# A change to a kernel

A Trainium2 kernel in raw Bass. Each change is traced through the code before it is run; then its result is given, and at the end why.

## The kernel

This version passes the check below. Parts that the changes do not touch are left out, as marked.

~~~python
from contextlib import ExitStack
from dataclasses import dataclass
import concourse.bass as bass
from concourse import mybir
F32 = mybir.dt.float32
BF16 = mybir.dt.bfloat16
I32 = mybir.dt.int32
U32 = mybir.dt.uint32
ALU = mybir.AluOpType
ACT = mybir.ActivationFunctionType
AX = mybir.AxisListType.X
P = 128
C = 128
BATCH = 2
SEQ = 1024
TOK = BATCH * SEQ
TILES = TOK // P
CHUNK = 512
CT = CHUNK // P
STEPS = TOK // CHUNK
HALVES = SEQ // CHUNK
# ... lines 22 to 24 left out
HEADS_A = 16
N_A = C // HEADS_A
DECAY = 64
MIX = 32
HEADS_B = 16
D_B = 64
PAIRS = HEADS_B * D_B // P
LEVELS = 5
QK = 3 * CHUNK
TILES_B = QK // P
EXPERTS = 32
INNER = 256
WROW = 2 * INNER + INNER // P * C
SLOT_ROWS = 32
SLOTS = 96
SIDE = P // SLOT_ROWS
# ... lines 41 to 43 left out
HALF_TILES = TILES // 2
TABLE = EXPERTS * HALF_TILES
WARM_FIRST, WARM_BETWEEN = 2, 1
assert SLOTS >= TOK // SLOT_ROWS + EXPERTS - 1 and RUNS % 8 == 0
CONST = {}
# ... lines 49 to 67 left out
def hybrid_block(nc, w, out):
    with ExitStack() as ctx:
        def sb(name, shape, dt=F32):
# ... lines 71 to 73 left out
        psum = ctx.enter_context(nc.psum_tensor("psum", [P, 8 * 512], F32))
        bank = [psum[:, i * 512:i * 512 + 512] for i in range(8)]
# ... lines 76 to 80 left out
        shared_up = sb("shared_up", [P, 2 * INNER])
        shared_down = sb("shared_down", [P, INNER // P * C])
        zeros = sb("zeros", [P, C])
        place_col = sb("place_col", [P, 2])
# ... lines 85 to 90 left out
        stat = sb("stat", [P, 4 * CT])
# ... lines 92 to 98 left out
        def constant(name):
            at, width = CONST[name]
            return const[:, at:at + width]
        ident = constant("ident")
# ... lines 103 to 110 left out
        dve_chain, act_chain, pool_chain = sem("dve_chain"), sem("act_chain"), sem("pool_chain")
# ... lines 112 to 168 left out
        def after(eng, signal, count):
            if count > 0:
                eng.wait_ge(signal, count)
        def turned(columns):
            return columns.rearrange("p (h q j) -> p j q h", q=2, j=4)
        def a_pe(pe):
# ... lines 175 to 263 left out
            def project_y(c):
                pe.wait_ge(s["yn_copied"], c + 1)
                pe.wait_ge(s["diag"], min(c + 2, STEPS))
                after(pe, s["added"], c)
                if c == 0:
                    pe.wait_ge(loaded_turned, TURNED_LOADS * 16)
                for t in range(CT):
                    i = pe.matmul(OB[:, t * C:t * C + C], a_ynt[:, t * P:t * P + P], wo_turned, start=True, stop=True)
                i.then_inc(s["o"], 1)
# ... lines 273 to 303 left out
            def keep_busy_last(n):
                pe.wait_ge(s["kv"], N_A * STEPS)
                for _ in range(n):
                    pe.matmul(WIDE[2][:, :], ident, wrkvo, start=True, stop=True)
            for c in range(STEPS + 1):
                now, next_, later_, back = c < STEPS, c + 1 < STEPS, c + 2 < STEPS, 1 <= c
# ... lines 310 to 322 left out
                    mix_out(c + 1)
                if back:
# ... lines 325 to 336 stand in the diff
                    decay_hidden(c + 1)
                    decay_out(c + 1)
                    project(c + 1, 0)
                else:
                    if now:
# ... lines 342 to 356 left out
                if c == STEPS - 1:
                    pe.wait_ge(s["kv"], N_A * c + HALF + 1)
# ... lines 359 to 365 stand in the diff
        def a_act(act):
            chain = Chain(act, act_chain)
            def norm_x(c):
                act.wait_ge(s["shift"], c + 1)
# ... lines 370 to 491 left out
            for c in range(STEPS + 1):
                now, next_, later_, back = c < STEPS, c + 1 < STEPS, c + 2 < STEPS, 1 <= c
# ... lines 494 to 497 left out
                if c == STEPS:
                    front_copy(act, 0, 1)
# ... lines 500 to 507 stand in the diff
                    decay_log(c + 1)
                if c == STEPS - 1:
# ... lines 510 to 512 left out
                if c == STEPS - 1:
                    front_norm(act, 0, 0)
                if next_:
# ... lines 516 to 531 stand in the diff
                if later_:
                    mix(c + 2)
                if c == 1:
# ... lines 535 to 540 stand in the diff
                pool.tensor_tensor(a_rstd[which][c], a_stats[which][c][:, 1:2 * CT:2], constant("half")[:, 0:CT], ALU.pow)\
                    .then_inc(s[("rstd", "rstd_y")[which]], 1)
# ... lines 543 to 548 left out
            def mixed(c, f):
                pool.wait_ge(s["shifted"], 2 * c + f - 1)
                pool.wait_ge(s["xx"], c + 1)
                pool.tensor_tensor(a_t[f], a_t[f], a_xx, ALU.mult).then_inc(s["tv"], 1)
            def products(c):
                pool.wait_ge(s["rkv"], 3 * c + 3)
                after(pool, s["diag_in"], c)
                pool.tensor_tensor(a_ruk, a_r[c % 2], a_k[c % 2], ALU.mult).then_inc(s["ruk"], 1)
            def weigh(c, m):
                pool.wait_ge(s["state"], N_A * c + m + 1)
                after(pool, s["picked"], 2 * c + (m >= HALF))
                pool.tensor_tensor(a_g[m % HALF], a_r[c % 2], a_state[:, m, 0:CHUNK], ALU.mult).then_inc(s["g"], 1)
            def diagonal(c):
                pool.wait_ge(s["diag"], c + 1)
                pool.tensor_tensor(a_diag, a_diag, a_v[c % 2], ALU.mult).then_inc(s["dv"], 1)
# ... lines 564 to 576 left out
            pool.tensor_copy(later_bf, constant("later")).then_inc(zero_row, 1)
            pool.memset(mask_bf, -1e30).then_inc(masks, 1)
# ... lines 579 to 586 stand in the diff
                    weigh(c, 1)
                if c == STEPS - 1:
                    front_power(pool, 0, 0)
# ... lines 590 to 608 left out
        def a_dve(dve):
# ... lines 610 to 622 left out
            def shift(which, c, seen):
                dve.wait_ge(s[("rstd", "rstd_y")[which]], seen)
                dve.scalar_tensor_tensor(a_shift[which][c], a_stats[which][c][:, 0:2 * CT:2], -1.0, a_rstd[which][c],
                                         ALU.mult, ALU.mult).then_inc(s[("shift", "shift_y")[which]], 1)
# ... lines 627 to 687 left out
            for c in range(STEPS):
# ... lines 689 to 717 left out
                if back:
                    shift(1, c - 1, c)
                if c == STEPS - 1:
                    front_shift(dve, 0, 1)
                for m in range(HALF, N_A):
# ... lines 723 to 738 stand in the diff
        used[0] = 0
        f_gated = [carve(CHUNK) for _ in range(2)]
        f_h = [carve(CHUNK) for _ in range(2)]
# ... lines 742 to 762 left out
        f_picks = [carve(TABLE) for _ in range(2)] + [carve(HALF_TILES)]
# ... lines 764 to 779 left out
        EARLY, EARLY_TILES, EARLY_AT = 2, 2 * CT, used[0] - WROW
        used[0] = EARLY_AT
        f_early_xs = carve(EARLY_TILES * ROW).rearrange("p (i c) -> p i c", c=ROW)
        f_early_xt, f_early_half = carve(EARLY * CHUNK), first_half()
# ... lines 784 to 801 left out
        PER.update(shift=STEPS - 1, xn=STEPS - 1)
        PER.update({n: 2 for n in "ids counts placed".split()})
        PER.update(scored=3)
        PER.update({n: 1 for n in "xn_last slot_col slot_row rows".split()})
        PER.update(shared=4 * STEPS, gated=2 * STEPS, h=2 * STEPS)
        gathered = [sem(f"f_gathered{c}") for c in range(STEPS)]
        scattered, returned = sem("f_scattered"), [sem(f"f_returned{j}") for j in range(4)]
        slot_in, w_slot = [sem(f"f_slot_in{j}") for j in range(8)], [sem(f"f_w_slot{j}") for j in range(6)]
        def front_done(eng, k, name, count):
            if count > 0:
# ... lines 812 to 824 stand in the diff
            return col[:, c * width:c * width + width]
        def front_statistics(dve, chain, c, between=lambda: None):
# ... lines 827 to 834 left out
            dve.tensor_scalar(var, var, EPS, None, ALU.add).then_inc(ln_var, 1)
        def front_power(pool, k, c):
            norm_power(pool, c + LN_F[k], f_stats[c][:, 1:2 * CT:2], f_rstd[c])
        def front_shift(dve, k, c):
            dve.wait_ge(ln_rstd, LN_F[k] + c + 1)
            dve.scalar_tensor_tensor(f_shift[c], f_stats[c][:, 0:2 * CT:2], -1.0, f_rstd[c], ALU.mult, ALU.mult)\
               .then_inc(t["shift"], 1)
        def front_norm(act, k, c):
            front_done(act, k, "shift", c + 1)
            for i in range(CT):
                ins = act.activation(rows_of(k, c)[:, i], x_tok[:, c * CHUNK + i * C:c * CHUNK + i * C + C],
                                     ACT.Identity, scale=f_rstd[c][:, i:i + 1], bias=f_shift[c][:, i:i + 1])
            ins.then_inc(t["xn"], 1)
        def front_turn(pe, k, c):
            if c == STEPS - 1:
                front_done(pe, k, "xn_last", 1)
            else:
                front_done(pe, k, "xn", c + 1)
            for i in range(CT):
                mm = pe.transpose(rows_bank(k, c)[:, i * P:i * P + P], rows_of(k, c)[:, i], ident)
            mm.then_inc(t["xt"], 1)
        def front_copy(act, k, c):
            front_done(act, k, "xt", c + 1)
            act.activation(turned_rows(k, c), rows_bank(k, c)[:, :], ACT.Copy).then_inc(t["xt_copied"], 1)
        def front_logits(pe, k, c):
            front_done(pe, k, "xt_copied", c + 1)
            for i in range(CT):
# ... lines 862 to 886 stand in the diff
        def front_score(act, k, part):
            front_done(act, k, "best", 2 * part + 2)
            cols = slice(part * HALF_TILES, part * HALF_TILES + HALF_TILES)
            if part == 0:
                act.activation(f_score[:, cols], f_best[:, cols], ACT.Exp, scale=-1.0).then_inc(t["scored"], 1)
            else:
                act.activation(f_score[:, cols], f_best[:, cols], ACT.Sigmoid).then_inc(t["scored"], 1)
        def front_inverse(dve, chain, k):
            front_done(dve, k, "scored", 1)
            score = f_score[:, 0:HALF_TILES]
            chain(dve.tensor_scalar(score, score, 1.0, None, ALU.add))
            dve.reciprocal(score, score).then_inc(t["scored"], 1)
        def front_scale(pool, k, c):
            front_done(pool, k, "xt", c + 1)
            front_done(pool, k, "scored", 2 if c < EARLY else 3)
            rows = rows_of(k, c)
# ... lines 903 to 925 left out
        def row_numbers(dve, chain, a, part):
            cols = slice(part * HALF_TILES, part * HALF_TILES + HALF_TILES)
            chain(dve.tensor_tensor(a.place, a.place, one_hot_of(part), ALU.mult))
            chain(dve.reduce_sum(f_place_row[:, cols], a.place.rearrange("p (e i) -> p i e", e=EXPERTS), AX))
            dve.tensor_copy(f_row[:, cols], f_place_row[:, cols]).then_inc(t["placed"], 1)
        def first_slots(dve, chain, k):
            a = half_of(k, 0)
            if k == 0:
                front_done(dve, k, "counts", 1)
            else:
                dve.wait_ge(h["logits_in"], EARLY + 1)
            chain(dve.tensor_tensor_scan(a.upto, tile_reset, a.counts, 0.0, ALU.mult, ALU.add))
            whole_slots(dve, chain, a)
            chain(dve.tensor_tensor_scan(a.taken, a.slots, zeros[:, 0:EXPERTS], 0.0, ALU.add, ALU.add))
            chain(dve.tensor_tensor(a.over, by(a.upto)[:, :, HALF_TILES - 1], a.slots, ALU.subtract))
            chain(dve.tensor_tensor(a.first, a.taken, a.slots, ALU.subtract))
        def first_rows(dve, chain, k):
            a = half_of(k, 0)
# ... lines 944 to 953 stand in the diff
            start = by(a.counts)[:, :, 0]
            chain(dve.tensor_tensor(start, start, before.over, ALU.add))
            chain(dve.tensor_tensor_scan(a.upto, tile_reset, a.counts, 0.0, ALU.mult, ALU.add))
            whole_slots(dve, chain, a)
            chain(dve.tensor_tensor_scan(a.taken, a.slots, zeros[:, 0:EXPERTS], before.taken[:, EXPERTS - 1:EXPERTS],
                                         ALU.add, ALU.add))
            chain(dve.tensor_tensor(a.first, a.taken, a.slots, ALU.subtract))
            chain(dve.tensor_tensor(a.jump, a.first, before.taken, ALU.subtract))
            chain(dve.tensor_tensor(a.place, a.upto, a.rank, ALU.add))
            chain(dve.scalar_tensor_tensor(by(a.upto), by(a.place), 0.0, spread(a.jump), ALU.is_ge, ALU.mult))
# ... lines 964 to 973 stand in the diff
                pe.matmul(bank[2 + n][:, :], shared_up[:, n * P:n * P + P], turned_rows(k, c),
                          start=True, stop=True).then_inc(t["shared"], 1)
        def shared_out(pe, k, c):
            front_done(pe, k, "h", 2 * c + 2)
            front_done(pe, k, "down", c)
            front_done(pe, k, "placed", 1)
            for i in range(CT):
                for half in range(2):
                    mm = pe.matmul(bank[6][:, i * C:i * C + C], f_h[half][:, i * P:i * P + P],
                                   shared_down[:, half * C:half * C + C], start=(half == 0), stop=(half == 1))
            mm.then_inc(t["y_shared"], 1)
        def gate_shared(act, k, c, n):
            front_done(act, k, "shared", 4 * c + 2 * n + 1)
            front_done(act, k, "h", 2 * (c - 1) + n + 1)
            act.activation(f_gated[n], bank[2 + n][:, :], ACT.Silu).then_inc(t["gated"], 1)
        def product_shared(dve, k, c):
            front_done(dve, k, "y_shared", c)
            for n in range(2):
                front_done(dve, k, "shared", 4 * c + 2 * n + 2)
                front_done(dve, k, "gated", 2 * c + n + 1)
                dve.tensor_tensor(f_h[n], f_gated[n], bank[4 + n][:, :], ALU.mult).then_inc(t["h"], 1)
        def add_shared(dve, k, c):
            chunk = x_tok[:, c * CHUNK:c * CHUNK + CHUNK]
            front_done(dve, k, "y_shared", c + 1)
            dve.tensor_tensor(chunk, chunk, bank[6][:, :], ALU.add).then_inc(t["down"], 1)
        def f_pe(pe, k):
            def done(eng, name, count):
                if count > 0:
# ... lines 1002 to 1020 stand in the diff
            pe.matmul(bank[7][0:1, 0:P], f_slot_col, ident, start=True, stop=True).then_inc(t["slot_row"], 1)
            shared_out(pe, k, late)
            for c in range(late + 1, STEPS):
                shared_in(pe, k, c)
# ... lines 1025 to 1035 left out
            def turn_in(s):
                pe.wait_ge(slot_in[s % 8], 16 * (RUNS // 8 * k + s // 8 + 1))
                pe.transpose(bank[s % 2][:, 0:P], f_gx[s % 8][:, 0:C], ident).then_inc(t["gx_t"], 1)
# ... lines 1039 to 1053 left out
            def down(s):
                done(pe, "sht", s + 1)
                done(pe, "y_copied", s - 1)
                for half in range(2):
                    for j, weights in enumerate(side_weights(s, 2 * INNER + half * C, C)):
                        rows = slice(half * P + SLOT_ROWS * j, half * P + SLOT_ROWS * j + SLOT_ROWS)
                        mm = pe.matmul(bank[6 + s % 2][SLOT_ROWS * j:SLOT_ROWS * j + SLOT_ROWS, 0:C], f_sht[s % 2][:, rows],
                                       weights, start=(half == 0), stop=(half == 1))
                mm.then_inc(t["y"], 1)
# ... lines 1063 to 1073 left out
        def f_act(act, k):
            def done(eng, name, count):
# ... lines 1076 to 1091 stand in the diff
                for n in range(2):
                    gate_shared(act, k, c, n)
            def copy_in(s):
                done(act, "gx_t", s + 1)
                done(act, "gu", s - 1)
                act.activation(f_gxt[s % 2], bank[s % 2][:, 0:P], ACT.Copy).then_inc(t["gxt"], 1)
            def gate(s):
                done(act, "gu", s + 1)
                done(act, "sh", s - 1)
                act.activation(f_sg[s % 2], bank[2 + s % 2][:, 0:INNER], ACT.Silu).then_inc(t["sg"], 1)
            def copy_y(s):
                done(act, "y", s + 1)
                after(act, returned[s % 4], 16 * (RUNS // 4 * k + s // 4))
                act.activation(f_gy[s % 4], bank[6 + s % 2][:, 0:C], ACT.Copy).then_inc(t["y_copied"], 1)
            def copy_weights(s):
                done(act, "y", s - 4)
                at = act.value_load(f_slot_at[0:1, SIDE * s + 1:SIDE * s + 2], min_val=0, max_val=(EXPERTS - 1) * WROW)
                act.activation(f_w_act[s % 5], experts[:, bass.ds(at, WROW)], ACT.Copy).then_inc(t["w_act"], 1)
# ... lines 1110 to 1122 left out
        def f_dve(dve, chain, k):
            def done(eng, name, count):
                if count > 0:
# ... lines 1126 to 1134 stand in the diff
                ins = dve.tensor_scalar(rows_of(k, c)[:, i], x_tok[:, c * CHUNK + i * C:c * CHUNK + i * C + C],
# ... lines 1136 to 1144 stand in the diff
            product_shared(dve, k, late)
            done(dve, "slot_row", 1)
            chain(dve.tensor_scalar(f_slot_row[0:1, :], bank[7][0:1, 0:SLOTS], float(WROW), None, ALU.mult))
            dve.tensor_copy(f_slot_at[0:1, :], f_slot_row[0:1, :]).then_inc(t["rows"], 1)
# ... lines 1149 to 1157 left out
            def copy_h(s):
                done(dve, "sh_t", s + 1)
                done(dve, "y", s - 1)
                dve.tensor_copy(f_sht[s % 2], bank[4 + s % 2][:, 0:INNER]).then_inc(t["sht"], 1)
            def copy_weights(s):
                done(dve, "y", s - 4)
                at = dve.value_load(f_slot_at[0:1, SIDE * s + 2:SIDE * s + 3], min_val=0, max_val=(EXPERTS - 1) * WROW)
                dve.tensor_copy(f_w_dve[s % 5], experts[:, bass.ds(at, WROW)]).then_inc(t["w_dve"], 1)
# ... lines 1166 to 1181 left out
        def scatter(pool, k, tiles):
            last = tiles[-1] // HALF_TILES
            front_done(pool, k, "scaled", 2 * last + 2)
            front_done(pool, k, "ids", last + 1)
            front_done(pool, k, "placed", last + 1)
            pool.wait_ge(zeroed, 64)
            for i in tiles:
                pool.indirect_dma_start(out=sorted_x[k], out_offset=bass.IndirectOffsetOnAxis(ap=f_row[:, i:i + 1], axis=0),
                                        in_=row_of(k, i), in_offset=None).then_inc(scattered, 16)
        def f_pool(pool, k):
            def done(eng, name, count):
                if count > 0:
                    eng.wait_ge(t[name], PER[name] * k + count)
# ... lines 1195 to 1206 stand in the diff
            def address(s):
                pool.wait_ge(slot_in[s % 8], 16 * (RUNS // 8 * k + s // 8 + 1))
# ... lines 1209 to 1218 left out
        def f_sp(sp, k):
# ... lines 1220 to 1222 left out
            def weights(s):
                done(sp, "y", s - 5)
                at = sp.value_load(f_slot_at[0:1, SIDE * s + 3:SIDE * s + 4], min_val=0, max_val=(EXPERTS - 1) * WROW)
                sp.dma_start(f_w[s % 6], w["experts"][:, bass.ds(at, WROW)]).then_inc(w_slot[s % 6], 16)
# ... lines 1227 to 1254 left out
        b_e = [carve(QK) for _ in range(2)]
        b_y, b_zt, b_rec, b_yn = carve(SEQ), carve(SEQ), carve(SEQ), carve(SEQ)
        b_rz = carve(SEQ // 32)
        b_w, b_wo = [carve(3 * P) for _ in range(2)], [carve(C) for _ in range(2)]
        b_bias = carve(C)
        b_ones = carve(D_B)
        b_bn, b_stats = carve(CT * 6), [carve(2 * CT) for _ in range(STEPS)]
# ... lines 1262 to 1268 stand in the diff
        assert used[0] <= BACK_AT, used[0]
        b_warm = carve(1)
# ... lines 1271 to 1273 left out
        for b in range(BATCH):
            at = 0
            for level in range(1, LEVELS + 1):
                width = SEQ // 2 ** level
                b_pool[b].append(coarse_of[b][0] if level == 1 else coarse_of[b][1][:, at:at + width])
                at += 0 if level == 1 else width
        h = {n: sem("b_" + n) for n in (
            "shift xn xt x pooled packed packed_odd ready coarse proj drained scored subbed turned expd weighed merged summed y_out z_out divided normed o biased "
            "acc logits_in").split()}
        w_in, wo_in, bias_in = [sem(f"b_w_in{r}") for r in range(2)], [sem(f"b_wo_in{r}") for r in range(2)], sem("b_bias_in")
# ... lines 1284 to 1292 stand in the diff
                filled += [("in", n + 1, j) for j in range(IN) if j not in IN_Y]
# ... lines 1294 to 1303 stand in the diff
        S, Y, Z = bank[2:4], bank[4:6], bank[6:8]
        def turned_in(c):
            return Z[c] if c < 2 else ring("turn", c, 0)
        scores_of = psum[:, 2 * 512:4 * 512].rearrange("p (h i k) -> p h i k", h=2, k=D_B)
        FINE, ROUGH = slice(0, 8), slice(8, TILES_B)
        def chunk_of(a, part):
            a = a[:, 0:2 * CHUNK] if part == FINE else a[:, 2 * CHUNK:QK]
            return a.rearrange("p (h i k) -> p h i k", h=2, k=D_B)
# ... lines 1312 to 1334 left out
        def places(r, i):
            if i < 8:
                return [(slice(0, 64), lambda a: a[:, 64 * i:64 * i + 64])]
            if i < 11:
                span, first = (2, 4 * (i - 8)) if i < 10 else (4, 0)
                return [(slice(0, 64), lambda a: a.rearrange("p (g c s) -> p g c s", c=32, s=span)
                         [:, first:first + 4, 16:32, span - 1])]
            found = [(slice(0, 32), lambda a: a.rearrange("p (g c s) -> p g c s", c=32, s=8)[:, :, 16:32, 7]),
                     (slice(32, 48), lambda a: a[:, 256 + 15:512:16])]
            if r == 1:
                found.append((slice(48, 64), lambda a: a[:, 31:512:32]))
            return found
# ... lines 1347 to 1357 left out
        def last_place(r, i, cols):
            return i == TILES_B - 1 and cols.stop == (48, 64)[r]
        def b_pe(pe):
# ... lines 1361 to 1405 left out
            def values(n):
                b = n // PAIRS
                for i in range(TILES_B):
# ... lines 1409 to 1414 left out
                    if i % 4 == 3:
                        mm.then_inc(h["proj"], 1)
            def scores(n, part):
# ... lines 1418 to 1423 left out
                for head in range(2):
                    rows = slice(head * D_B, head * D_B + D_B)
                    mask = mask_bf[rows, rough * 64:rough * 64 + 64].unsqueeze(1).to_broadcast([D_B, count, 64])
                    pe.matmul(S[head][:, 0:64 * count], pair_bf[rows, :], mask, start=True, stop=False)
                for i in range(part.start, part.stop):
                    for r in range(2):
                        for head in range(2):
                            rows = slice(head * D_B, head * D_B + D_B)
                            at = (i - part.start) * 64
# ... lines 1433 to 1438 stand in the diff
                pe.wait_ge(h["expd"], 2 * n + rough + 1)
                pe.wait_ge(h["drained"], IN * n + (8 if rough else 7))
# ... lines 1441 to 1444 left out
                for i in range(part.start, part.stop):
                    for head in range(2):
                        for r in range(2):
                            rows, out = slice(64 * r, 64 * r + 64), slice(64 * head, 64 * head + 64)
                            for cols, place in places(r, i):
                                mm = pe.matmul(place(Y[r][out]), b_v[n % 2][rows, i, out], e[rows, head, i - part.start, cols],
                                               start=(i == 0), stop=last_place(r, i, cols))
                mm.then_inc(h["weighed"], 1)
            def add_weights(n):
                pe.wait_ge(h["merged"], MERGES * n + MERGES)
                after(pe, h["z_out"], n)
                for head in range(2):
                    for r in range(2):
                        rows, out = slice(64 * r, 64 * r + 64), slice(64 * head, 64 * head + 64)
                        mm = pe.matmul(Z[r][out], b_ones[rows], b_e[n % 2][rows, head * CHUNK:head * CHUNK + CHUNK],
                                       start=True, stop=True)
                mm.then_inc(h["summed"], 1)
            def project_out(n):
                pe.wait_ge(wo_in[n % 2], 16 * (n // 2) + 16)
# ... lines 1464 to 1472 stand in the diff
            turn_x(0)
            keep_busy(1)
# ... lines 1475 to 1485 left out
            for n in range(UNITS + 1):
                new, now, old = n + 1 < UNITS, n < UNITS, n >= 1
# ... lines 1488 to 1511 left out
                        count_tokens(pe, 1, 0)
                if n in (2, 3):
# ... lines 1514 to 1530 stand in the diff
                for t in range(CT):
                    i = act.activation(b_norm[c][:, t * C:t * C + C], x_tok[:, c * CHUNK + t * C:c * CHUNK + t * C + C],
# ... lines 1533 to 1575 left out
            def copy_places():
                front_done(act, 1, "counts", 1)
                act.activation(b_low[:, 0:2 * TABLE], ring("place", 0, 0)[:, 0:2 * TABLE], ACT.Copy).then_inc(h["logits_in"], 1)
# ... lines 1579 to 1590 left out
            for n in range(UNITS + 1):
                new, now, old = n + 1 < UNITS, n < UNITS, n >= 1
                if old:
                    copy_y(n - 1)
# ... lines 1595 to 1601 stand in the diff
                if new:
                    for j in range(4, IN):
# ... lines 1604 to 1606 left out
                for kind, c, j in AMONG.get(n, []):
                    if kind == "rows":
                        front_copy(act, 1, c)
                    elif kind == "logits":
                        copy_logits(c)
                    else:
# ... lines 1613 to 1621 stand in the diff
                    pack(1)
        def b_dve(dve, chain):
            def statistics(c):
                chain(add_experts(dve, 0, c))
                for t in range(CT):
                    i = dve.bn_stats(b_bn[:, 6 * t:6 * t + 6], x_tok[:, c * CHUNK + t * C:c * CHUNK + t * C + C])
                chain(i)
                for t in range(CT):
                    i = dve.bn_aggr(b_stats[c][:, 2 * t:2 * t + 2], b_bn[:, 6 * t:6 * t + 6])
                chain(i)
                var = b_stats[c][:, 1:2 * CT:2]
                dve.tensor_scalar(var, var, EPS, None, ALU.add).then_inc(ln_var, 1)
# ... lines 1634 to 1639 left out
            def shift(c):
                dve.wait_ge(ln_rstd, LN_B + c + 1)
                dve.scalar_tensor_tensor(b_shift[c], b_stats[c][:, 0:2 * CT:2], -1.0, b_rstd[c], ALU.mult, ALU.mult)\
                   .then_inc(h["shift"], 1)
# ... lines 1644 to 1653 left out
            def soften(n, part):
# ... lines 1655 to 1665 left out
                cols = slice(0, 2 * CHUNK) if part == FINE else slice(2 * CHUNK, QK)
                dve.transpose(b_e[n % 2][:, cols], b_s[:, cols]).then_inc(h["turned"], 1)
            def divide(n):
                dve.wait_ge(h["summed"], n + 1)
                dve.transpose(b_zt, psum[:, 6 * 512:8 * 512]).then_inc(h["z_out"], 1)
                dve.wait_ge(h["z_out"], n + 1)
# ... lines 1672 to 1679 left out
            def gather_out(n, j):
                dve.wait_ge(h["biased"], n // PAIRS + 1)
                dve.wait_ge(h["o"], 2 * n + j + 1)
                at = n // PAIRS * SEQ + j * CHUNK
                part = slice(at, at + CHUNK)
# ... lines 1685 to 1691 stand in the diff
                    dve.wait_ge(h["drained"], IN * n + 2 * which + 2)
                    if which == 0:
# ... lines 1694 to 1713 left out
            pool_rest(0)
            coarsen(0)
# ... lines 1716 to 1721 stand in the diff
                if n == 1:
                    dve.wait_ge(h["packed"], 1)
# ... lines 1724 to 1745 stand in the diff
                if n + 1 < UNITS:
# ... lines 1747 to 1769 stand in the diff
                    pool.tensor_tensor(whole, whole, some, ALU.add).then_inc(h["merged"], 1)
# ... lines 1771 to 1778 left out
            def pool_first(c):
# ... lines 1780 to 1782 left out
                pool.tensor_tensor(to, two[:, :, :, 0], two[:, :, :, 1], ALU.add).then_inc(h["pooled"], 1)
            def pool_rest(b):
                for level in range(2, LEVELS + 1):
                    pool.wait_ge(h["pooled"], pooled_up_to(level - 1, b))
                    two = b_pool[b][level - 2].rearrange("p (n two) -> p n two", two=2)
                    pool.tensor_tensor(b_pool[b][level - 1], two[:, :, 0], two[:, :, 1], ALU.add).then_inc(h["pooled"], 1)
# ... lines 1789 to 1802 left out
            for n in range(UNITS):
# ... lines 1804 to 1822 left out
                for j in range(2):
                    part = slice(j * CHUNK, j * CHUNK + CHUNK)
# ... lines 1825 to 1841 stand in the diff
                  .then_inc(w_in[n % 2], 16)
            def out_weights_in(n):
                sp.dma_start(b_wo[n % 2], w["w_out"][n % PAIRS]).then_inc(wo_in[n % 2], 16)
            sp.dma_start(b_bias, w["b_out"].to_broadcast([P, C])).then_inc(bias_in, 16)
# ... lines 1846 to 1938 left out
        at, width = CONST[name]
# ... lines 1940 to 1996 left out
~~~

## The check

Each version is built for the chip and then run in the instruction-level simulator with its race detector on. The run must end, and the outputs must be finite and agree with the reference within bounds. A version can fail by a data race, a semaphore race, a deadlock, NaN or inf, wrong values, a read of memory that it has not written, or a refusal by the build. The simulator fills memory that was never written with NaN and refuses most reads of bytes that still belong to an earlier tile. The race detector takes semaphore waits and drains, with what follows from them, as order. Queue order serves between TensorE's matmuls and transposes, except in the row-tile case below; on another engine it does not order a compute instruction's write after an earlier compute instruction's read, whatever the distance. It also counts as data races, when nothing orders them, two engines on one PSUM bank and 32-partition quadrant, reads included; two matmuls from different row tiles of one tiling mode into one bank and quadrant; and two Pool instructions in which different Q7 cores both read or both write the same 16 partitions, the cores being counted from each operand's start partition. A wait on an engine's compute instruction covers its earlier compute instructions. Most reads of SBUF or PSUM bytes last written under another tensor's name are refused, padding included.

## Change 1, to the kernel above

~~~diff
--- before.py
+++ after.py
@@ -325,12 +325,15 @@
                     turn_y(c - 1)
                 if next_ and c < 2:
                     keep_busy(c, 2 - c)
-                if c >= 2:
+                if 2 <= c < STEPS:
                     project_y(c - 2)
                 if c == STEPS:
+                    front_done(pe, 0, "best", 1)
+                    shared_in(pe, 0, 0)
+                    front_done(pe, 0, "best", 2)
+                    front_turn(pe, 0, 2)
                     pe.wait_ge(s["y"], STEPS)
                     count_tokens(pe, 0, 0)
-                    shared_in(pe, 0, 0)
                 if now:
                     spread_rows(c, 1)
                 if next_:
@@ -359,7 +362,9 @@
                     front_turn(pe, 0, 0)
                     keep_busy_last(1)
                     pe.wait_ge(loaded_later, LATER_LOADS * 16)
+                    project_y(c - 1)
                     front_logits(pe, 0, 0)
+                    pe.wait_ge(s["state"], N_A * STEPS)
                     front_turn(pe, 0, 1)
                 if c == STEPS:
                     project_y(c - 1)
@@ -500,8 +505,7 @@
                 if back:
                     copy_y(c - 1)
                 if c == STEPS:
-                    front_score(act, 0, 0)
-                    act.activation(stat[:, 0:1], zeros[:, 0:1], ACT.Silu)
+                    front_norm(act, 0, 2)
                 if next_:
                     shift_mixed(c + 1)
                     hidden(c + 1)
@@ -516,16 +520,16 @@
                     projected(c + 1, 0)
                 if back:
                     norm_y(c - 1)
-                if c == STEPS - 1:
-                    front_norm(act, 0, 1)
                 if c == STEPS:
-                    gate_shared(act, 0, 0, 0)
+                    front_score(act, 0, 0)
+                    front_copy(act, 0, 2)
                 if next_:
                     projected(c + 1, 1)
                     copy_diagonal(c)
                 if back:
                     copy_back(c - 1)
                 if c == STEPS:
+                    gate_shared(act, 0, 0, 0)
                     gate_shared(act, 0, 0, 1)
                 if next_:
                     projected(c + 1, 2)
@@ -535,6 +539,7 @@
                     masks_in()
                 if c == STEPS - 1:
                     front_copy(act, 0, 0)
+                    front_norm(act, 0, 1)
         def a_pool(pool):
             def power(which, c, seen):
                 pool.wait_ge(s[("var", "var_y")[which]], seen)
@@ -579,8 +584,8 @@
             for c in range(STEPS + 1):
                 now, next_, later_, back = c < STEPS, c + 1 < STEPS, c + 2 < STEPS, 1 <= c
                 if c == STEPS:
+                    front_power(pool, 0, 2)
                     power(1, c - 1, c)
-                    front_power(pool, 0, 2)
                 if now:
                     products(c)
                     weigh(c, 0)
@@ -723,16 +728,15 @@
                     scan(c, m)
                 if c == 0:
                     own_rows()
-            route(dve, chain, 0, 0, 2)
-            statistics(1, STEPS - 1)
             add_output(STEPS - 2)
-            front_inverse(dve, chain, 0)
-            shift(1, STEPS - 1, STEPS)
             dve.wait_ge(s["added"], STEPS - 1)
             front_statistics(dve, chain, STEPS - 2)
+            route(dve, chain, 0, 0, 1)
+            front_shift(dve, 0, 2)
+            statistics(1, STEPS - 1)
+            route(dve, chain, 0, 1, 1, lambda: shift(1, STEPS - 1, STEPS))
             first_slots(dve, chain, 0)
-            front_shift(dve, 0, 2)
-            first_rows(dve, chain, 0)
+            front_inverse(dve, chain, 0)
             add_output(STEPS - 1)
             dve.wait_ge(s["added"], STEPS)
             return chain
@@ -812,13 +816,13 @@
                 eng.wait_ge(t[name], PER[name] * k + count)
         def rows_bank(k, c):
             if k == 0:
-                return bank[(2, 3, 1, 0)[c]]
+                return bank[(2, 1, 1, 0)[c]]
             return ring("rows", c, 0) if c < EARLY else bank[c % 2]
         def logits_bank(k, c, chunks=1):
             if k == 1 and c < EARLY:
                 return ring("logits", c, 0)[:, 0:CT * EXPERTS]
-            at = c % 2 * CT * EXPERTS
-            return (bank[0] if k == 1 else bank[(2, 1)[c // 2]])[:, at:at + chunks * CT * EXPERTS]
+            at = c % 2 * CT * EXPERTS if k == 1 else 0
+            return (bank[0] if k == 1 else rows_bank(k, c))[:, at:at + chunks * CT * EXPERTS]
         def half_of(k, part):
             return f_half1 if part else f_half0 if k == 0 else f_half_early
         def part_of(col, c, width=CT):
@@ -862,25 +866,29 @@
                 mm = pe.matmul(logits_bank(k, c)[:, i * EXPERTS:i * EXPERTS + EXPERTS],
                                turned_rows(k, c)[:, i * P:i * P + P], gate_w[:, :], start=True, stop=True)
             mm.then_inc(t["logits"], 1)
-        def route(dve, chain, k, c, chunks):
+        def route(dve, chain, k, c, chunks, between=lambda: None):
+            width = chunks * CT * EXPERTS
             if k == 1 and c < EARLY:
                 dve.wait_ge(h["logits_in"], c + chunks)
-                logit, picks = b_low[:, 0:TABLE], b_picks
+                logit, picks = b_low[:, c * CT * EXPERTS:c * CT * EXPERTS + width], b_picks
             else:
                 front_done(dve, k, "logits", c + chunks)
-                logit, picks = logits_bank(k, c, 2), f_picks
-            wide_shape = [P, chunks * CT, EXPERTS]
+                logit, picks = logits_bank(k, c, chunks), f_picks
+            shape = [P, chunks * CT, EXPERTS]
             logit = logit.rearrange("p (i e) -> p i e", e=EXPERTS)
             best = f_best[:, c * CT:c * CT + chunks * CT]
-            wide = lambda a: a.unsqueeze(2).to_broadcast(wide_shape)
-            is_best, key = (a.rearrange("p (i e) -> p i e", e=EXPERTS) for a in picks[0:2])
-            falling = constant("expert_rank").unsqueeze(1).to_broadcast(wide_shape)
+            wide = lambda a: a.unsqueeze(2).to_broadcast(shape)
+            is_best, key = (a[:, 0:width].rearrange("p (i e) -> p i e", e=EXPERTS) for a in picks[0:2])
+            rank = picks[2][:, 0:chunks * CT]
+            falling = constant("expert_rank").unsqueeze(1).to_broadcast(shape)
             chain(dve.reduce_max(best, logit, AX))
             chain(dve.tensor_tensor(is_best, logit, wide(best), ALU.is_ge))
             chain(dve.tensor_tensor(key, is_best, falling, ALU.mult))
-            chain(dve.reduce_max(picks[2], key, AX))
-            dve.tensor_tensor(one_hot_of(c // 2).rearrange("p (e i) -> p i e", e=EXPERTS), falling, wide(picks[2]),
-                              ALU.is_equal).then_inc(t["best"], chunks)
+            chain(dve.reduce_max(rank, key, AX))
+            between()
+            at = c % 2 * CT
+            dve.tensor_tensor(one_hot_of(c // 2).rearrange("p (e i) -> p i e", e=EXPERTS)[:, at:at + chunks * CT, :],
+                              falling, wide(rank), ALU.is_equal).then_inc(t["best"], chunks)
             front_done(dve, k, "best", c + chunks)
         def one_hot_of(part):
             return f_one_hot[:, part * TABLE:part * TABLE + TABLE]
@@ -944,10 +952,6 @@
             chain(dve.tensor_tensor(a.place, a.upto, a.rank, ALU.add))
             chain(dve.tensor_tensor(by(a.place), by(a.place), spread(a.first), ALU.add))
             row_numbers(dve, chain, a, 0)
-            chain(dve.tensor_scalar(a.cmp[:, 0:EXPERTS], a.taken, place_col[:, 1:2], None, ALU.is_le))
-            chain(dve.reduce_sum(a.cmp[:, EXPERTS:], a.cmp[:, 0:EXPERTS], AX))
-            chain(dve.scalar_tensor_tensor(a.cmp[:, EXPERTS:], a.cmp[:, EXPERTS - 1:EXPERTS], -float(EXPERTS), a.cmp[:, EXPERTS:],
-                                           ALU.mult, ALU.add))
         def second_places(dve, chain, k):
             before, a = half_of(k, 0), half_of(k, 1)
             front_done(dve, k, "counts", 2)
@@ -964,10 +968,14 @@
             chain(dve.tensor_tensor(a.place, a.place, a.upto, ALU.add))
             chain(dve.tensor_tensor(by(a.place), by(a.place), spread(before.taken), ALU.add))
             row_numbers(dve, chain, a, 1)
+            chain(dve.tensor_scalar(before.cmp[:, 0:EXPERTS], before.taken, place_col[:, 1:2], None, ALU.is_le))
+            chain(dve.reduce_sum(before.cmp[:, EXPERTS:], before.cmp[:, 0:EXPERTS], AX))
+            chain(dve.scalar_tensor_tensor(before.cmp[:, EXPERTS:], before.cmp[:, EXPERTS - 1:EXPERTS], -float(EXPERTS), before.cmp[:, EXPERTS:],
+                                           ALU.mult, ALU.add))
             chain(dve.tensor_scalar(before.cmp[:, 0:EXPERTS], a.taken, place_col[:, 1:2], None, ALU.is_le))
             chain(dve.reduce_sum(f_slot_col, before.cmp, AX))
             dve.tensor_scalar(f_slot_col, f_slot_col, EXPERTS - 1.0, None, ALU.min).then_inc(t["slot_col"], 1)
-        LATE = (1, 2)
+        LATE = (1, 1)
         def shared_in(pe, k, c):
             front_done(pe, k, "h", 2 * c)
             for n in (0, 2, 1, 3):
@@ -1002,19 +1010,18 @@
                     eng.wait_ge(t[name], PER[name] * k + count)
             late = LATE[k]
             if k == 0:
-                front_turn(pe, k, 2)
                 front_logits(pe, k, 2)
+                for _ in range(4):
+                    pe.matmul(rows_bank(k, 3)[:, :], ident, shared_up[:, :], start=True, stop=True)
                 front_turn(pe, k, 3)
                 front_logits(pe, k, 3)
                 shared_out(pe, k, 0)
             else:
-                shared_out(pe, k, 0)
-                shared_in(pe, k, 1)
                 front_turn(pe, k, 2)
                 front_turn(pe, k, 3)
                 front_logits(pe, k, 2)
                 front_logits(pe, k, 3)
-                shared_out(pe, k, 1)
+                shared_out(pe, k, 0)
             count_tokens(pe, k, 1)
             shared_in(pe, k, late)
             done(pe, "slot_col", 1)
@@ -1076,16 +1083,12 @@
                 if count > 0:
                     eng.wait_ge(t[name], PER[name] * k + count)
             if k == 0:
-                front_norm(act, k, 2)
-                front_copy(act, k, 2)
                 front_copy(act, k, 3)
             else:
                 gate_shared(act, k, 0, 0)
+                front_norm(act, k, 2)
                 gate_shared(act, k, 0, 1)
-                front_norm(act, k, 2)
-                gate_shared(act, k, 1, 0)
                 front_copy(act, k, 2)
-                gate_shared(act, k, 1, 1)
                 front_copy(act, k, 3)
             front_score(act, k, 1)
             for c in range(LATE[k], STEPS):
@@ -1126,9 +1129,10 @@
                     eng.wait_ge(t[name], PER[name] * k + count)
             if k == 0:
                 front_statistics(dve, chain, 3)
-                product_shared(dve, k, 0)
+                first_rows(dve, chain, k)
             else:
                 row_ids(dve, k)
+                first_rows(dve, chain, k)
             c = STEPS - 1
             dve.wait_ge(ln_rstd, LN_F[k] + STEPS)
             for i in range(CT):
@@ -1136,9 +1140,12 @@
                                         f_stats[c][:, 2 * i:2 * i + 1], f_rstd[c][:, i:i + 1], ALU.subtract, ALU.mult)
             ins.then_inc(t["xn_last"], 1)
             if k == 1:
-                add_shared(dve, k, 0)
-                product_shared(dve, k, 1)
-            route(dve, chain, k, 2, 2)
+                product_shared(dve, k, 0)
+                route(dve, chain, k, 2, 2)
+            else:
+                route(dve, chain, k, 2, 1)
+                product_shared(dve, k, 0)
+                route(dve, chain, k, 3, 1)
             late = LATE[k]
             add_shared(dve, k, late - 1)
             second_places(dve, chain, k)
@@ -1195,12 +1202,12 @@
             if k == 0:
                 front_scale(pool, k, 0)
                 front_scale(pool, k, 1)
-                scatter(pool, k, range(0, 2))
                 front_power(pool, k, 3)
-                scatter(pool, k, range(2, HALF_TILES))
+                scatter(pool, k, range(0, HALF_TILES))
             else:
                 front_power(pool, k, 2)
                 front_power(pool, k, 3)
+                scatter(pool, k, range(0, HALF_TILES))
             front_scale(pool, k, 2)
             front_scale(pool, k, 3)
             scatter(pool, k, range(HALF_TILES, TILES))
@@ -1262,7 +1269,7 @@
         b_rstd, b_shift = ([carve(CT) for _ in range(STEPS)] for _ in range(2))
         assert used[0] <= EARLY_AT, (used[0], EARLY_AT)
         b_low = arena[:, used[0]:EARLY_AT]
-        b_picks = [b_low[:, TABLE:2 * TABLE], f_early_half["upto"], b_low[:, 2 * TABLE:2 * TABLE + HALF_TILES]]
+        b_picks = [b_low[:, TABLE:TABLE + CT * EXPERTS], b_low[:, TABLE + CT * EXPERTS:2 * TABLE], b_low[:, 2 * TABLE:2 * TABLE + CT]]
         f_half_early = Half(place=b_low[:, TABLE:2 * TABLE], counts=b_low[:, 0:TABLE], rank=b_low[:, TABLE:2 * TABLE],
                             **f_early_half)
         b_norm = [b_y[:, 0:CHUNK], b_y[:, CHUNK:SEQ]] + [carve(CHUNK) for _ in range(2)]
@@ -1284,9 +1291,9 @@
         UNITS = BATCH * PAIRS
         IN, IN_Y = 8, (2, 3)
         MERGES = LEVELS
-        SCATTERED_FIRST = 5
-        AMONG = {PAIRS + 3: [("rows", 0, 0), ("rows", 1, 0)], PAIRS + 4: [("logits", 0, 0), ("logits", 1, 0)],
-                 PAIRS + 5: [("place", 0, 0)]}
+        LAST = UNITS - 1
+        AMONG = {PAIRS + 3: [("rows", 0, 0)], PAIRS + 4: [("rows", 1, 0), ("logits", 0, 0)], PAIRS + 5: [("logits", 1, 0)],
+                 PAIRS + 6: [("place", 0, 0)]}
         filled = []
         for n in range(-1, UNITS + 1):
             if n + 1 < UNITS:
@@ -1294,10 +1301,12 @@
             filled += AMONG.get(n, [])
             if n in (2, 3):
                 filled += [("turn", n, 0)]
-            if n >= 1:
+            if 1 <= n < UNITS:
                 filled += [("out", n - 1, j) for j in range(2)]
         turn_of = {f: i for i, f in enumerate(filled)}
         def ring(kind, n, j):
+            if kind == "out" and n == LAST:
+                n = LAST - 1
             if kind == "in" and j in IN_Y:
                 return Y[j - IN_Y[0]]
             return bank[turn_of[kind, n, j] % 2]
@@ -1433,6 +1442,18 @@
                             mm = pe.matmul(S[head][64 * r:64 * r + 64, at:at + 64], qk_block(b_q, i, r)[rows],
                                            qk_block(b_k, i, r)[rows], start=False, stop=(i == part.stop - 1))
                 mm.then_inc(h["scored"], 1)
+            def sum_weights(n, part):
+                e = chunk_of(b_e[n % 2], part)
+                after(pe, h["z_out"], n)
+                for i in range(part.start, part.stop):
+                    for head in range(2):
+                        for r in range(2):
+                            rows, out = slice(64 * r, 64 * r + 64), slice(64 * head, 64 * head + 64)
+                            for cols, place in places(r, i):
+                                mm = pe.matmul(place(Z[r][out]), b_ones[rows], e[rows, head, i - part.start, cols],
+                                               start=(i == 0), stop=last_place(r, i, cols))
+                if part == ROUGH:
+                    mm.then_inc(h["summed"], 1)
             def weighted(n, part):
                 rough = part == ROUGH
                 e = chunk_of(b_e[n % 2], part)
@@ -1464,9 +1485,11 @@
                 for i in range(SEQ // P):
                     if i % 4 == 0:
                         pe.wait_ge(h["normed"], 2 * n + i // 4 + 1)
-                        bank_free("out", n, i // 4)
+                        if n < LAST:
+                            bank_free("out", n, i // 4)
                     mm = pe.matmul(ring("out", n, i // 4)[:, i % 4 * C:i % 4 * C + C], b_yn[:, i * P:i * P + P],
-                                   b_wo[n % 2], start=True, stop=True)
+                                   b_wo[n % 2], start=(n < LAST - 1 or n < LAST and i % 4 == 0),
+                                   stop=(n < LAST - 1 or n == LAST and i % 4 == 3))
                     if i % 4 == 3:
                         mm.then_inc(h["o"], 1)
             keep_busy(12)
@@ -1514,17 +1537,21 @@
                     turn_x(n)
                 if now:
                     weighted(n, FINE)
-                if n == UNITS:
+                if n < LAST:
+                    if old:
+                        project_out(n - 1)
+                    weighted(n, ROUGH)
+                    scores(n + 1, FINE)
+                    add_weights(n)
+                elif n == LAST:
+                    weighted(n, ROUGH)
+                    sum_weights(n, FINE)
+                    sum_weights(n, ROUGH)
+                    project_out(n - 1)
+                else:
+                    project_out(n - 1)
                     pe.wait_ge(h["y_out"], UNITS)
                     shared_in(pe, 1, 0)
-                if old:
-                    project_out(n - 1)
-                if now:
-                    weighted(n, ROUGH)
-                if new:
-                    scores(n + 1, FINE)
-                if now:
-                    add_weights(n)
         def b_act(act):
             def norm_x(c):
                 act.wait_ge(h["shift"], c - 1)
@@ -1595,7 +1622,7 @@
                 if new:
                     for j in range(4):
                         drain(n + 1, j)
-                if n == PAIRS + 5:
+                if n == PAIRS + 6:
                     front_score(act, 1, 0)
                 if now:
                     exponents(n, FINE)
@@ -1613,9 +1640,8 @@
                         copy_places()
                 if now:
                     exponents(n, ROUGH)
-                if n == PAIRS + 2:
-                    front_norm(act, 1, 0)
-                    front_norm(act, 1, 1)
+                if n in (PAIRS + 2, PAIRS + 3):
+                    front_norm(act, 1, n - PAIRS - 2)
                 if n in (1, 2):
                     norm_x(n + 1)
                 if n == 6:
@@ -1685,7 +1711,7 @@
                 dve.tensor_tensor(x_tok[:, part], x_tok[:, part], ring("out", n, j)[:, :], ALU.add)\
                    .then_inc(h["acc"], 1)
             def sums_of(n, c, between=lambda: None):
-                dve.wait_ge(h["acc"], 2 * n + c % HALVES + 1)
+                dve.wait_ge(h["acc"], 2 * min(n, LAST - 1) + c % HALVES + 1)
                 front_statistics(dve, chain, c, between)
             def coarsen(n):
                 for which, a in enumerate((b_q, b_k)):
@@ -1716,6 +1742,8 @@
             for n in range(0, UNITS + 1):
                 if n < UNITS:
                     soften(n, FINE)
+                if n == LAST:
+                    soften(n, ROUGH)
                 if n == 0:
                     statistics(2)
                     statistics(3)
@@ -1724,22 +1752,20 @@
                     dve.wait_ge(h["packed_odd"], 1)
                 if n >= 1:
                     divide(n - 1)
-                if n == PAIRS + 5:
+                if n == PAIRS + 6:
                     front_inverse(dve, chain, 1)
-                if n == PAIRS + 6:
-                    first_rows(dve, chain, 1)
                 if n == UNITS:
-                    product_shared(dve, 1, 0)
-                if n < UNITS:
+                    first_slots(dve, chain, 1)
+                if n < LAST:
                     soften(n, ROUGH)
                 if n == 0:
                     shift(2)
                     shift(3)
-                if n >= 1:
+                if n >= 1 and n != LAST:
                     gather_out(n - 1, 0)
                 if n == UNITS:
                     sums_of(n - 1, 2)
-                if n >= 1:
+                if n >= 1 and n != LAST:
                     gather_out(n - 1, 1)
                 if n == UNITS:
                     sums_of(n - 1, 3, lambda: front_shift(dve, 1, 2))
@@ -1747,23 +1773,20 @@
                     coarsen(n + 1)
                 if n == PAIRS:
                     sums_of(n - 1, 0)
-                    sums_of(n - 1, 1)
                 if n == PAIRS + 1:
+                    sums_of(PAIRS - 1, 1)
                     front_shift(dve, 1, 0)
+                if n == PAIRS + 2:
                     front_shift(dve, 1, 1)
                 if n == PAIRS + 3:
                     early_row_ids(dve)
-                if n == PAIRS + 4:
-                    route(dve, chain, 1, 0, 2)
-                if n == PAIRS + 5:
-                    first_slots(dve, chain, 1)
-            dve.wait_ge(h["acc"], 2 * UNITS)
+                if n in (PAIRS + 4, PAIRS + 5):
+                    route(dve, chain, 1, n - PAIRS - 4, 1)
+            dve.wait_ge(h["acc"], 2 * LAST)
         def b_pool_engine(pool):
             def merge(n):
                 pool.wait_ge(h["expd"], 2 * n + 2)
                 pool.wait_ge(h["weighed"], 2 * n + 1)
-                if n == UNITS - 1:
-                    pool.wait_ge(scattered, 16 * (TILES + SCATTERED_FIRST))
                 for j, (whole, some) in enumerate(merged_columns(b_e[n % 2])):
                     if j:
                         pool.wait_ge(h["merged"], MERGES * n + j)
@@ -1825,17 +1848,12 @@
                     pool.wait_ge(h["divided"], 2 * n + j + 1)
                     after(pool, h["o"], 2 * (n - 1) + j + 1)
                     pool.tensor_tensor(b_yn[:, part], b_y[:, part], b_rec[:, part], ALU.mult).then_inc(h["normed"], 1)
-                if n + 1 < UNITS:
+                if n + 1 < LAST:
                     merge(n + 1)
-                if n in (PAIRS + 4, PAIRS + 5, PAIRS + 6):
+                if n == PAIRS + 5:
                     pool.wait_ge(h["merged"], MERGES * (n + 2))
-                if n == PAIRS + 4:
                     front_scale(pool, 1, 0)
                     front_scale(pool, 1, 1)
-                if n == PAIRS + 5:
-                    scatter(pool, 1, range(0, SCATTERED_FIRST))
-                if n == PAIRS + 6:
-                    scatter(pool, 1, range(SCATTERED_FIRST, HALF_TILES))
         def b_sp(sp):
             def weights_in(n):
                 sp.dma_start(b_w[n % 2].rearrange("p (n c) -> p n c", c=P), w["w_qkv"][n % PAIRS])\
~~~

### Trace

1. Hunks in order.
   - a_pe: `project_y(c - 2)` limited to c<STEPS. At c==STEPS come shared_in(0,0) behind best 1, front_turn(2) behind best 2, then count_tokens. At c==3, `project_y(c - 1)` and a wait on `s["state"]` are added.
   - a_act: front_norm 2, front_score, front_copy 2 and the gates are reordered. front_norm(0,1) follows front_copy(0,0).
   - a_pool: front_power(2) precedes power(1).
   - a_dve tail: two single-chunk routes; first_rows leaves.
   - rows_bank k=0 becomes (2,1,1,0); logits share the rows bank.
   - route takes `between` and sliced picks; `cmp` work moves to second_places; LATE=(1,1).
   - f_pe, f_act, f_dve and f_pool are reordered.
   - Phase B: b_picks, AMONG, ring "out" for LAST, sum_weights, project_out start/stop flags, b_pe, b_act, b_dve and b_pool schedules.

2. PE at c=3 (k=0). front_turn(0) writes bank 2. project_y(2) writes OB, and front_logits(0) writes bank 2 columns 0:128 after xt_copied 1. Its wait on front_copy(act,0,0) covers the ACT read of bank 2. `pe.wait_ge(s["state"], N_A * STEPS)` precedes front_turn(1) into bank 1, whose former user is presumably the phase A state path. The uses of bank 1 are in left-out lines, so that wait is the printed order. The project_y calls now run c=2: 0; c=3: 1 and 2; c=4: 3. Each `s["o"]` is counted once, totalling 4.

3. Does project_y(2) at c=3 deadlock? It needs yn_copied 3, i.e. copy_back(2) on ACT at c=3, and `after(pe, s["added"], 2)`, i.e. add_output(1) on DVE. ACT's copy_back(2) at c=3 precedes front_copy(act,0,0), which needs front_turn(0), and that is before project_y(2) on PE. add_output(1) is due in loop lines that are left out; the tail holds add_output(2) and add_output(3), so 0 and 1 are in the loop. copy_back(2) needs turn_y(2), printed as `turn_y(c - 1)` at c=3, earlier on PE. No cycle is visible.

4. `front_norm(act, 0, 1)` after front_copy(0,0) needs shift 2, from front_shift(dve,0,1) at c=3 in the loop. front_turn(1) waits xn 2. `front_copy(act, 0, 1)` at c==STEPS follows. Good.

5. Tail cycle, k=0. DVE: add_output(2) needs o 3, which is project_y(2). Then statistics of chunk 2 give ln_var and Pool front_power(2). route(0,0,1) waits logits 1; best becomes 1. front_shift(2) waits ln_rstd LN_F+3; statistics(1,3) follows. route(1): logits 2.
   - PE at c=4: front_logits(0,1) must be issued before the best waits; its place is in left-out lines or it is unchanged. turn_y(3) sits at line 325, just before the changed block. It needs copy_y(3) on ACT.
   - shift(1,3,4) is the `between` of route(0,1,1), which needs logits 2 and bank 1. If front_logits(0,1) were after the wait for best 2 there would be a cycle. Its line is not printed.
   - However, `shared_in` waits `best` 1, after turn_y(3)? turn_y(3) waits on copy_y(3), which ACT reaches ahead of `front_norm(act, 0, 2)`. front_shift(2) precedes route(1) on DVE. No cycle.

6. ACT at c=4: front_copy(1), copy_y(3), front_norm(2), norm_y(3), front_score(0,0) (best 2), front_copy(2) (xt 3), copy_back(3), then the gates. front_copy(2) needs front_turn(2) on PE, after turn_y(3), shared_in(0,0) and best 2. shared_in needs "h" 0 and nothing from later ACT. DVE reaches best 2 after shift(1,3), which needs rstd_y 4 from Pool power(1,3), behind front_power(2), behind ln_var of chunk 2. All earlier on DVE. Fine.

7. Pool order: front_power(2) then power(1,3). norm_power waits ln_var at LN_F+3, which is chunk 2's statistics. DVE does that before statistics(1,3). Consistent.

8. Banks at c=4: shared_in writes banks 2, 4, 3, 5 (n = 0, 2, 1, 3). Bank 2 holds logits 0, whose reader is route(0): best 1 covers it, since `then_inc(t["best"])` is after the reads. Banks 3, 4 and 5: earlier phase A readers. Before, shared_in came after `pe.wait_ge(s["y"], STEPS)` and count_tokens; now before. Bank users of y are unknown; WIDE and OB banks are in left-out lines. keep_busy_last writes WIDE[2]. PE was past turn_y(3), which itself needs copy_y(3) on ACT, and the scans. `copy_y(c - 1)` on ACT precedes norm_y in the same iteration, and turn_y(3) waits on copy_y(3) done, which covers ACT's earlier instructions. So s["y"] reads are covered. The WAR on bank 1: front_turn(2) after best 2 (route(1) read of logits in bank 1). Bank 1's rows 1 were read by front_copy(1), before logits 1. Closed.

9. turn_y's own bank is read by copy_back(3), which now runs after front_copy(2). If turn_y's bank were among 2..5 or 1, shared_in or front_turn(2) would overwrite it before copy_back. Old order: shared_in followed turn_y(3) too, with `s["y"]` between, and the old front_turn(2) came in f_pe, after project_y(3) and so after copy_back. Is turn_y's bank 1? Old rows bank (2,3,1,0) used 3 for rows 1 and bank 1 for chunk 2 only in f_pe. The bank of turn_y is in left-out lines; not guessed. WIDE[2] in keep_busy_last waits on "kv", suggesting wide banks for the state path, which fits the new state wait for bank 1.

10. f_pe k=0: front_logits(2) in bank 1 after xt_copied 3. Dummy matmuls write rows_bank(0,3), bank 0; front_turn(3) into bank 0 then follows. The dummy's operand shared_up is [P,512]: fits 512 columns. Bank 0's last readers in phase A: PE has passed project_y(3) by then, but the bank-0 reader is unseen; front_turn(3) had the xn_last wait which came after more DVE work, whereas the dummies have only xt_copied 3 and project_y(3)'s waits. project_y(3) waits yn_copied 4, i.e. ACT is through copy_back(3), and `added` 3. If OB were bank 0, add_output(3) would race with the dummies. OB's number is left out. Does front_logits(0) to bank 2 rather than 0 help? count_tokens(0,0) writes a bank too. Unresolved; the numbers are not printed.

11. DVE f_dve k=0: statistics 3, first_rows, xn_last, route 2, product_shared(0), route 3, then add_shared(0), second_places. shared_out(0) on PE waits h 2, and "placed" 1 from first_rows. front_logits(3) needs xt_copied 4 from front_copy(3). route(3) needs logits 4, issued before shared_out. product_shared needs gated, done on ACT. Bank 6 (shared_out) against count_tokens' bank: the "placed" wait closes that. Good. shared_in(1) writes bank 2..5; h 2 and gates done. front_score(0,1) needs best 4.

12. `first_slots` runs before front_inverse; counts 1 needs count_tokens(0,0), which needs best 2 and `s["y"]`. add_output(3) after: needs project_y(3) on PE, after count_tokens. front_inverse needs scored 1 from ACT, after best 2. Fine. Does first_rows in f_dve come before scatter? `placed` is waited on. a.cmp moved to second_places uses before.taken; place_col [:,1:2] unchanged. before.taken is not overwritten between: second_places reads it. Is `cmp` aliased with something in Half? For k=1 f_half_early includes cmp in carved space; later chunks leave it. Moving it after row_numbers of part 1 writes only `before.cmp`, which the old code already kept alive until the same place.

13. Phase A route shape: slice `[:, at:at+4, :]` on one_hot viewed p i e: at = 0 or 4 of 8 tiles. Writes disjoint halves. key sliced to width 128. rank width 4 of 8. Good. For route(k, 2, 2): at 0, 8 tiles; width 256. logits for k=1, c=2: bank 0, `at` 0. For k=1 c=3 at 128. Good.

14. b_picks: is_best b_low[256:384], key [384:512], rank [512:516]. For route(1,2,2) c≥EARLY uses f_picks. route(1,0,1) reads b_low[:,0:128], route(1,1,1) reads [128:256]. copy_places writes b_low[0:512] after counts 1, which needs best 2: safe. Waits logits_in c+1: fine.

15. AMONG: one "logits" per slot. The PE's AMONG positions: n=PAIRS+4 = 12: rows 1 and logits 0; n=13 logits 1; n=14 place. UNITS=16, LAST=15. rows 0 at n=11. ACT front_norm at n=10 (chunk 0) and 11 (chunk 1), after AMONG on ACT at 11 (front_copy 0 needs xn 1 from n=10). front_norm(1) at n=11 ready for n=12. DVE shifts at n=9, 10. rstd chunk 1 from Pool: sums_of(7,1) now at n=9. acc wait 2*7+2=16: gathers of unit 7 at n=8. Pool's front_power(1,·) is in left-out lines; it waits ln_var. Chunk 1's statistics moved one unit later, so the Pool may block in the loop. If Pool's front_power(1,1) sits in iteration n=PAIRS before work that DVE n=8/9 needs, DVE would reach sums_of at n=9 after divide(8), soften and gather_out(8), which needs o, which needs normed by Pool unit 8. Pool line places unseen (1804-1822); Pool's normalise of unit n is tied to h["divided"]. A cycle depends on unseen code; the author left those lines unchanged.

16. LAST handling: PE n=15: weighted(15,FINE) waits (weighed, drained), weighted ROUGH, sum_weights FINE, ROUGH, project_out(14). sum_weights reads b_e[15%2] unmerged; merge(15) is skipped by `n + 1 < LAST`. MERGES waits: add_weights not run at 15. Pool: merge(14) at n=13. n=13: `h["merged"]` ≥ 5*15 = 75: merges 0..14 gives 75. Fine. "summed" once per unit: 16. b_e rows: places over all 12 tiles cover every column of both halves exactly as the Y accumulation, with start only at i==0.

17. start=(i==0) in sum_weights: places(r,0) writes columns 0:64 with first_mm; this clears the bank's bits in the quadrants, and later tiles overwrite or accumulate. The Trainium skill says each bank × quadrant clears on first_mm; Z[r][out] for r=0,1 are banks 6, 7, heads separate partitions 0:64 and 64:128. Same scheme as Y. Row tiles: r=0 uses rows 0:64, r=1 uses 64:128, into different banks. b_ones[rows] is [64, 64]: D_B columns. Good. Z reuse: z_out waited via `after(pe, h["z_out"], 15)`. divide increments z_out once per unit, printed. The exponents: expd 2n+2 is waited by weighted ROUGH. Good.

18. project_out at 14 and 15: ring("out",15,j) = ring("out",14,j). n=14: start = (i%4==0), stop False; n=15: start False, stop at i%4==3. The four C-column blocks of one bank: first_mm at block 0 clears all bits in the bank; blocks 1..3 overwrite; unit 15 adds. Between unit 14 and 15 does anything write those two banks (0 and 1)? filled after ("out",14,*): n=15 has no "in", AMONG none; n=16 adds nothing. PE at n=16: project_out(15), preceded by shared_in? In the `else` project_out(15) comes first. Where do k=1 rows 2,3 go: banks 0,1 in f_pe (front_turn 2, 3) — front_turn(2) waits xn 3, which needs sums_of chunk 2 reading x_tok after gather_out. Bank 0 is then free only if gather_out(15,·) has read it; both gathers for n=16 (gather_out(15,0) and (15,1)) must precede. front_turn(1,2) writes bank 0; xn 3 depends on shift 3, in `lambda` inside sums_of(15,3), after gather_out(15,1). Closed.

19. gather_out is skipped at n==LAST (unit 14) and run at n=16 for unit 15: total 30 acc increments = 2*LAST. sums_of(15,2) waits 2*14+0+1=29; c=3: 30. First gather gives 29. Good. `o` counts: unit 14 incs still 2, with waits 2*15+j+1. b_yn WAR by Pool `after(pool, h["o"], 2*(n-1)+j+1)` intact. bank_free for n=14 is run. project_out(14) at PE n=15 needs normed 29, 30 from Pool, behind divide(14), which DVE runs after both soften(15) parts.

20. bank_free for "out" elsewhere uses the previous occupant's reader. turn_of has no ("out",15,*), and the LAST skip avoids it. For k=1 chunk-to-chunk counting of kinds such as rows, "logits" frees are derived from `filled`, reordered per AMONG. PE runs "in" n+1, AMONG, turn, out, the same order.

21. soften(15,ROUGH) on DVE at n=15 before divide(14): b_s single buffer, scores(15,ROUGH) on PE must precede weighted FINE; exponents(15,FINE) must free b_s? scores(ROUGH) writes S after soften(FINE) reads. PE's scores(n,ROUGH) lies in left-out lines 1488-1511, ahead of weighted(FINE). DVE soften ROUGH waits scored; no dependency on divide(14). b_e[1] at unit 15 has unit 13's reader add_weights(13), and divide(13) at n=14 waited summed 14. Closed. b_e[n%2] also read by merge(13), covered by add_weights.

22. n=16: PE project_out(15), y_out 16, shared_in(1,0) to banks 2..5. y_out reads of banks 4,5 waited; banks 2,3 scores read by soften, long done. DVE n=16: divide(15), first_slots, gathers, sums. first_slots waits logits_in 3 from n=14's place copy. It was moved from 13 to 16. front_inverse at n=14 waits scored 1; ACT front_score(1,0) at n=14 needs best 2 from DVE route(1,1) at n=13. count_tokens(1,0) on PE at n=14 needs best 2. Fine.

23. Pool: front_scale(1,0),(1,1) at n=PAIRS+5=13, with scored 2 from DVE n=14's front_inverse. Pool at n=13 has already normalised unit 13 (h["divided"] 13 from DVE n=14's divide(13)). DVE's order at n=14: divide(13), then front_inverse. Then gather_out(13) needs o. Pool blocked on front_scale until front_inverse; DVE's divide and inverse need ACT front_score (n==14, after drains of unit 15). ACT drain(15,0..3) needs PE in-projections of unit 15, at PE n=14. No Pool dependence beyond merge(14), which precedes on Pool. But soften(14) etc. do not need Pool. PE n=14: project_out(13) needs normed, already done by Pool. No cycle.

24. merged 75 wait: ok. In scatter k=1, moved to f_pool after front_power(2),(3): waits placed 1 by first_rows in f_dve; `front_power(pool,1,2)` needs DVE sums. Sources rows are scaled. The removed `scattered` wait in merge likely guarded DMA queue depth, not data. No cycle. `down` counts: add_shared(late-1=0) once; PE shared_out(1) later via late=1; gating loop from c=1. `product_shared(1)` is `late`. Complete for c=0..3.

25. early memory: front_turn k=1 c=2 to bank 0 while logits_bank(1,2) is also bank 0: front_logits(2) after front_turn(3) and xt_copied 3; logits 3 in bank 0 cols 128:256. As before.

26. first_rows for k=1 now in f_dve after row_ids: row_ids writes ids, perhaps in shared scratch; unseen. The half-early upto buffer no longer serves as picks, so it remains clear. f_half_early lies in EARLY_AT regions; place counts in b_low survive from copy_places at n=14 to f_dve. b_low is arena[used:EARLY_AT]; overlay by b_norm carve happens after used, inside the same region! `b_norm = ... carve(CHUNK)` ×2 is used only at n=1 to 3, long before. f_dve work might overlay phase-B arena: f_gated, f_h at arena start (used[0]=0), written by gate_shared from ACT after n=16. f_picks and f_h lie within the arena's low part; b_low begins above b buffers. f_gx/f_gxt may overlap b_low, but they come only after rows. route(1,2,2) writing f_picks comes after first_rows, and front_norm into rows_of 2,3 for k=1 now runs before first_rows reads finish. rows_of(1,2) versus b_low is in left-out carving; before, first_rows at n=14 preceded it all, so any overlap of f_xs rows, f_h or f_gated with b_low would now clash. gate_shared(1,0) formerly also followed first_rows loosely. This is the riskiest unseen spot.

27. Ranking. No printed line yields a certain fault. Unseen lines carry the risk: bank numbers of OB and turn_y against shared_in, front_turn(2) and the bank-0 dummies (steps 8 to 10), and the overlay of b_low by phase F buffers (step 26). The riskiest printed access is project_out(15) accumulating over unit 14's bank, closed by `start=(n < LAST - 1 or n < LAST and i % 4 == 0)` with no intervening writer. The forecast is a pass; a data race is the next likeliest outcome.

Verdict before the run: it passes the check (chance of passing: 66 in 100).

### Result

The version passed the check. It also gave the right result on a Trainium2 chip.

## Why change 1 passed

A near version failed with a data race:

~~~text
PsumBankConflict: PSUM bank conflict (core 0): PE WRITE(psum) and the earlier DVE READ(psum) both use PSUM bank 2, partitions 0-31, and nothing orders them: the earlier instruction is DVE instruction #194 and engine PE is only synchronized with DVE instructions through #182.
Prior Instruction I-10015 : DVE TensorTensor wait:S[dve_chain]>=35 out=[dt.float32@arena_set+12926:[[23808, 128], [1, 128]]] in=[dt.float32@psum_set+1024:[[4096, 128], [1, 128]], dt.float32@arena_set+23496:[[23808, 128], [1, 4], [0, 32]]] op=AluOpType.is_ge  update:S[dve_chain]++1
[cut]
~~~

From that version to this one:

~~~diff
--- before.py
+++ after.py
@@ -329,5 +329,7 @@
                     project_y(c - 2)
                 if c == STEPS:
+                    front_done(pe, 0, "best", 1)
                     shared_in(pe, 0, 0)
+                    front_done(pe, 0, "best", 2)
                     front_turn(pe, 0, 2)
                     pe.wait_ge(s["y"], STEPS)
@@ -363,4 +365,5 @@
                     project_y(c - 1)
                     front_logits(pe, 0, 0)
+                    pe.wait_ge(s["state"], N_A * STEPS)
                     front_turn(pe, 0, 1)
                 if c == STEPS:
@@ -814,5 +817,5 @@
         def rows_bank(k, c):
             if k == 0:
-                return bank[(2, 3, 1, 0)[c]]
+                return bank[(2, 1, 1, 0)[c]]
             return ring("rows", c, 0) if c < EARLY else bank[c % 2]
         def logits_bank(k, c, chunks=1):
@@ -1486,5 +1489,6 @@
                             bank_free("out", n, i // 4)
                     mm = pe.matmul(ring("out", n, i // 4)[:, i % 4 * C:i % 4 * C + C], b_yn[:, i * P:i * P + P],
-                                   b_wo[n % 2], start=(n < LAST), stop=(n != LAST - 1))
+                                   b_wo[n % 2], start=(n < LAST - 1 or n < LAST and i % 4 == 0),
+                                   stop=(n < LAST - 1 or n == LAST and i % 4 == 3))
                     if i % 4 == 3:
                         mm.then_inc(h["o"], 1)
~~~

The easiest place to break is bank 2 at `c == STEPS`. `front_logits(pe, 0, 0)` puts chunk 0's logits in its columns 0:128, and `route(dve, chain, 0, 0, 1)` reads them there. `shared_in(pe, 0, 0)` now stands ahead of `pe.wait_ge(s["y"], STEPS)` and `count_tokens(pe, 0, 0)`, and its n = 0 matmul writes `bank[2 + n]`. The line `front_done(pe, 0, "best", 1)` holds PE until the last instruction of that route, which follows both logit reads.

The near version lacked that line. Its message names a DVE `is_ge` reading psum offset 1024, that is 2 * 512, bank 2, 128 columns, and a PE write with nothing ordering it. The PE instruction is not named; it is likely the n = 0 matmul of `shared_in`.

There chunk 1's logits also sat in bank 3, which `shared_in` writes too. With `rows_bank` now `(2, 1, 1, 0)` they sit in bank 1, so `best` 1 is enough for `shared_in`; `best` 2 then guards `front_turn(pe, 0, 2)` into bank 1.

In the earlier kernel `shared_in` came after `count_tokens`, whose wait is left out; it likely supplied the order. The deciding rule, two engines on one bank and quadrant unordered, is in the message and in the Trainium skill's PSUM page, where it is a hardware error.

The trace in hindsight. The forecast was right. Step 8 decided it: `best` 1 covers bank 2, `best` 2 covers bank 1. Steps 18 and 19 rightly close the accumulation of unit 15 onto unit 14.

False: step 16, "weighted(15,FINE) waits (weighed, drained)": the printed waits are on `expd` and `drained`, and `weighed` is what it increments. Also false: step 23 has DVE's divide need `front_score`, but its printed waits are on `summed` and `z_out`, and only `front_inverse`, after it, waits on `scored`; the waits on `h["divided"]` for unit 13 are for 27 and 28, not 13. Step 26 has `gate_shared` write `f_h` and `front_norm` write chunk 3's rows for k = 1; `product_shared` and the `xn_last` instructions, both on DVE, write those.

Steps 3, 5, 8, 9, 10, 15 and 26 rested partly on left-out lines. Step 24's claim that the removed `scattered` wait "guarded DMA queue depth, not data" was a guess, and wrong on the queue depth: `scatter(pool, k, range(HALF_TILES, TILES))` issues eight such DMAs in a row without that wait. The pass settles, for the simulator, the doubts over the banks of `OB` and `turn_y`, the bank 0 dummy matmuls, the Pool cycle and the `b_low` overlay; the chip run gave the right result.

To carry over. When a matmul block is moved ahead of a wait, list each PSUM bank it writes and find the wait on that bank's last reader on another engine; here logits still read by the Vector engine shared bank 2 with the moved block.
